# A change to a kernel

A Trainium2 kernel in Tile for eight cores. Each change is traced through the code before it is run; then its result is given, and at the end why.

## The inputs

From the reference program:

~~~python
kernel_name = 'mk_adaln_d1_jaxref_r8_43ea11'
~~~

The reference program's inputs, by name, type and shape, before any split over the cores:

~~~text
L0_attn_x: bfloat16 [4, 512, 256]
L0_attn_wq: bfloat16 [256, 256]
L0_attn_wk: bfloat16 [256, 64]
L0_attn_wv: bfloat16 [256, 64]
L0_attn_wo: bfloat16 [256, 256]
L0_ffn_gate_w: bfloat16 [16, 256]
L0_ffn_expert_up_w: bfloat16 [16, 352, 256]
L0_ffn_expert_down_w: bfloat16 [16, 256, 176]
L0_ffn_shared_up_w: bfloat16 [704, 256]
L0_ffn_shared_down_w: bfloat16 [256, 352]
L0_c: bfloat16 [4, 256]
L0_wmod: bfloat16 [256, 1536]
~~~

## The kernel

This version passes the check below.

~~~python
import contextlib
import math
import ml_dtypes
import numpy as np
import concourse.bass as bass
from concourse import mybir
from concourse.kernels.custom_comms.operand import get_peer_info
from concourse.libnrt import PhysicalAddress, logical_to_physical_core_id
ACT = mybir.ActivationFunctionType
ALU = mybir.AluOpType
AX = mybir.AxisListType
BF = mybir.dt.bfloat16
F32 = mybir.dt.float32
REPEAT = 2
GROUPS = [list(range(8))]
def input_shard_spec():
    return {
        "L0_attn_x": (("core_a", "core_b"), None, None),
        "L0_c": (("core_a", "core_b"), None),
    }
def _tables():
    f = np.arange(64)[None, :]
    p = np.arange(128)[:, None]
    masks = np.stack([2 * f + j >= p for j in range(2)]).astype(np.float32)
    ident = np.eye(128, dtype=np.float32)
    ones8 = np.zeros((128, 4, 32), np.float32)
    for i in range(4):
        ones8[:, i, 8 * i : 8 * i + 8] = 1
    key = np.arange(256)[None, :]
    caps = np.stack([np.where(key <= 2 * p + j, 3.3e38, -3.3e38) for j in range(2)]).astype(np.float32)
    b = ml_dtypes.bfloat16
    return masks.astype(b), ident.astype(b), ones8.reshape(128, 128).astype(b), caps.astype(b)
def kernel(tc, ins, outs):
    nc = tc.nc
    out = outs[0]
    x, c = ins["L0_attn_x"], ins["L0_c"]
    wq, wk, wv, wo = (ins["L0_attn_" + n] for n in ("wq", "wk", "wv", "wo"))
    gate_w, eu, ed = ins["L0_ffn_gate_w"], ins["L0_ffn_expert_up_w"], ins["L0_ffn_expert_down_w"]
    su, sd, wmod = ins["L0_ffn_shared_up_w"], ins["L0_ffn_shared_down_w"], ins["L0_wmod"]
    np_mask, np_id, np_ones8, np_cap = _tables()
    d_mask, d_id = nc.inline_tensor(np_mask, name="t_mask"), nc.inline_tensor(np_id, name="t_id")
    d_ones8 = nc.inline_tensor(np_ones8, name="t_ones")
    d_cap = nc.inline_tensor(np_cap, name="t_cap")
    with (
        tc.sbuf_pool(name="w", bufs=1) as w,
        tc.sbuf_pool(name="st", bufs=4) as st,
        tc.sbuf_pool(name="pp", bufs=8) as pp,
        tc.tile_pool(name="dp", bufs=1, space=bass.MemoryType.DRAM) as dp,
        tc.psum_pool(name="ps", bufs=3) as ps,
        tc.psum_pool(name="pm", bufs=2) as pm,
        contextlib.ExitStack() as es,
    ):
        ET = mybir.EngineType
        es.enter_context(tc.manual_schedule(engines={ET.PE, ET.Activation, ET.DVE, ET.Pool, ET.SP}))
        def S():
            return ps.tile([128, 2, 512], F32, name="s")
        def M(dt=F32):
            return pm.tile([128, 512 if dt == F32 else 1024], dt, name="m")
        xa = w.tile([128, 4, 256], BF, name="xa")
        xv = x[0].rearrange("(k p) d -> p k d", p=128)
        cT = w.tile([128, 2], BF, name="cT")
        wm = w.tile([128, 2, 1536], BF, name="wm")
        wmv = wmod[:, :].rearrange("(k p) n -> p k n", p=128)
        ident = w.tile([128, 128], BF, name="ident")
        ones8 = w.tile([128, 4, 32], BF, name="ones8")
        wqs = w.tile([128, 2, 288], BF, name="wqs")
        nc.vector.memzero(wqs[:, :, 256:288])
        wks = w.tile([128, 2, 64], BF, name="wks")
        wkp = w.tile([128, 2, 8, 32], BF, name="wkp")
        wvs = w.tile([128, 2, 64], BF, name="wvs")
        wos = w.tile([128, 2, 256], BF, name="wos")
        mask = w.tile([128, 64], BF, name="mask")
        cap = w.tile([128, 256], BF, name="cap")
        xo = w.tile([128, 2, 256], BF, name="xo")
        wdn = w.tile([128, 2, 16, 48], BF, name="wdn")
        sdn = w.tile([128, 2, 352], BF, name="sdn")
        gwT = w.tile([128, 2, 16], BF, name="gwT")
        suT = w.tile([128, 2, 704], BF, name="suT")
        euT = w.tile([128, 2, 5632], BF, name="euT")
        edT = w.tile([128, 1, 4096], BF, name="edT")
        nc.sync.dma_start(out=xa[:, 0:2], in_=xv[:, 0:2])
        nc.scalar.dma_start(out=cT[:], in_=c[0].rearrange("(k p) -> p k", p=128))
        nc.gpsimd.dma_start(out=ident[:], in_=d_id[:, :])
        nc.gpsimd.dma_start(out=ones8[:].rearrange("p a b -> p (a b)"), in_=d_ones8[:, :])
        nc.sync.dma_start(out=xa[:, 2:4], in_=xv[:, 2:4])
        nc.scalar.dma_start(out=wm[:, :, 0:512], in_=wmv[:, :, 0:512])
        nc.sync.dma_start(out=wks[:], in_=wk[:, :].rearrange("(k p) n -> p k n", p=128))
        nc.sync.dma_start(out=wqs[:, :, 0:256], in_=wq[:, :].rearrange("(k p) n -> p k n", p=128))
        nc.sync.dma_start(out=wvs[:], in_=wv[:, :].rearrange("(k p) n -> p k n", p=128))
        j = nc.sync.partition_id() % 2
        jpe = nc.tensor.partition_id() % 2
        nc.sync.dma_start(out=mask[:], in_=d_mask[bass.ds(j, 1)].squeeze(0))
        nc.sync.dma_start(out=xo[:], in_=x[0].rearrange("(t p two) d -> two p t d", two=2, p=128)[bass.ds(j, 1)].squeeze(0))
        nc.sync.dma_start(out=wm[:, :, 512:1536], in_=wmv[:, :, 512:1536])
        nc.sync.dma_start(out=wos[:], in_=wo[:, :].rearrange("(k p) n -> p k n", p=128))
        nc.sync.dma_start(out=sdn[:], in_=sd[:, :].rearrange("(k p) n -> p k n", p=128))
        for k in range(2):
            nc.sync.dma_start(out=wdn[:, k], in_=ed[:, k * 128 : (k + 1) * 128, 128:176].rearrange("e p i -> p e i"))
        nc.sync.dma_start(out=cap[:], in_=d_cap[bass.ds(j, 1)].squeeze(0))
        nc.sync.dma_start_transpose(out=gwT[:], in_=gate_w[:, :])
        nc.sync.dma_start_transpose(out=suT[:], in_=su[:, :])
        nc.sync.dma_start_transpose(out=euT[:], in_=eu[:, :, :].flatten_outer_dims())
        nc.sync.dma_start_transpose(out=edT[:], in_=ed[:, :, :].flatten_outer_dims()[:, 0:128])
        warm = w.tile([128, 512], BF, name="warm")
        nc.vector.memzero(warm[:])
        dum = w.tile([128, 2], F32, name="dum")
        nc.scalar.activation(dum[:], warm[:, 0:2], ACT.Exp)
        nc.vector.memzero(wkp[:])
        ebase = w.tile([128, 16], F32, name="ebase")
        mhalf = w.tile([128, 4], F32, name="mhalf")
        onec = w.tile([128, 1], BF, name="onec")
        nc.gpsimd.memset(onec[:], 1.0)
        gs = w.tile([128, 2, 8], F32, name="gs")
        cwb = w.tile([128, 2, 128], BF, name="cwb")
        nc.gpsimd.memset(mhalf[:], -0.5)
        nc.gpsimd.memset(ebase[:], math.e)
        nc.gpsimd.memset(gs[:], -1e30)
        nc.gpsimd.memset(cwb[:], 0.0)
        vpad = w.tile([128, 4, 8, 160], BF, name="vpad")
        nc.vector.memzero(vpad[:, 0:2].rearrange("p k g c -> p (k g c)").bitcast(F32))
        nc.gpsimd.memset(vpad[:, 2:4].rearrange("p k g c -> p (k g c)").bitcast(F32), 0.0)
        pw = M()
        def dummies(n):
            for _ in range(n):
                nc.tensor.matmul(pw[:], lhsT=warm[:, 0:128], rhs=warm[:], start=True, stop=True)
        dummies(14)
        sc = w.tile([128, 2], F32, name="sc")
        nc.scalar.activation(sc[:], cT[:], ACT.Exp, scale=-1.0)
        nc.vector.tensor_scalar_add(sc[:], sc[:], 1.0)
        nc.vector.reciprocal(sc[:], sc[:])
        scb = w.tile([128, 2, 128], BF, name="scb")
        scv = w.tile([128, 2], BF, name="scv")
        nc.vector.tensor_mul(scv[:], sc[:], cT[:])
        mods = w.tile([128, 8], F32, name="mods")
        def mod_mm(m0):
            p = M()
            for a in range(2):
                for dc in range(2):
                    for k in range(2):
                        o = (m0 + a) * 256 + dc * 128
                        nc.tensor.matmul(
                            p[:, 2 * a + dc : 2 * a + dc + 1], lhsT=wm[:, k, o : o + 128], rhs=scv[:, k : k + 1],
                            start=(k == 0), stop=(k == 1),
                        )
            return p
        def mod_evac(dst, p):
            nc.vector.tensor_copy(dst[:, 0:2], p[:, 0:2])
            nc.vector.tensor_scalar_add(dst[:, 2:4], p[:, 2:4], 1.0)
        def ln_stats(src, n):
            stt = st.tile([128, n, 6], F32, name="lnst")
            agg = st.tile([128, n, 2], F32, name="lnag")
            for b in range(n):
                nc.vector.bn_stats(out=stt[:, b], in_=src[:, b])
            for b in range(n):
                nc.vector.bn_aggr(out=agg[:, b], in_=stt[:, b])
            rs = st.tile([128, n], F32, name="lnrs")
            nc.vector.tensor_scalar_add(rs[:], agg[:, :, 1], 1e-5)
            nc.gpsimd.tensor_tensor(rs[:], rs[:], mhalf[:, 0:n], op=ALU.pow)
            return agg, rs
        def ln_norm(dst, src, n, agg, rs):
            for b in range(n):
                nc.vector.tensor_scalar(
                    dst[:, b], src[:, b], agg[:, b, 0:1], rs[:, b : b + 1], op0=ALU.subtract, op1=ALU.mult
                )
        xn = w.tile([128, 4, 256], BF, name="xn")
        hT = w.tile([128, 2, 256, 2], BF, name="hT")
        hflat = hT[:].rearrange("p c f two -> p c (f two)")
        QT = w.tile([128, 2, 2, 4, 128], BF, name="QT")
        KT = w.tile([128, 2, 512], BF, name="KT")
        def h_transpose(hf):
            if hf == 0:
                pt = ps.tile([128, 2, 1024], BF, name="s")
            else:
                pt = M(BF)[:].rearrange("p (c n) -> p c n", c=2)
            for dc in range(2):
                for kb in range(2):
                    nc.tensor.transpose(
                        pt[:, dc, kb * 128 : (kb + 1) * 128],
                        xn[:, 2 * hf + kb, dc * 128 : (dc + 1) * 128], ident[:],
                    )
            return pt
        def h_evac(hf, pt, dc, eng):
            o, i = hflat[:, dc, hf * 256 : (hf + 1) * 256], pt[:, dc, 0:256]
            if eng == "v":
                nc.vector.tensor_scalar(o, i, mods[:, 2 + dc : 3 + dc], mods[:, dc : dc + 1], op0=ALU.mult, op1=ALU.add)
            else:
                nc.scalar.activation(o, i, ACT.Identity, scale=mods[:, 2 + dc : 3 + dc], bias=mods[:, dc : dc + 1])
        def qk_mm(hf, t):
            p = S()
            for k in range(2):
                nc.tensor.matmul(
                    p[0:128, 1, 0:256], lhsT=wkp[:, k, 4 * t : 4 * t + 4].rearrange("p g d -> p (g d)")[:, 0:128],
                    rhs=hflat[:, k, hf * 256 : (hf + 1) * 256], start=(k == 0), stop=(k == 1),
                )
            for i in range(4):
                o = t * 128 + i * 8
                for k in range(2):
                    nc.tensor.matmul(
                        p[0:128, 0, i * 128 : (i + 1) * 128], lhsT=wqs[:, k, o : o + 128],
                        rhs=hT[:, k, hf * 128 : (hf + 1) * 128, bass.ds(jpe, 1)].squeeze(2),
                        start=(k == 0), stop=(k == 1),
                    )
            return p
        def kB_mm():
            p = M()
            for t in range(2):
                for k in range(2):
                    nc.tensor.matmul(
                        p[0:128, t * 256 : (t + 1) * 256],
                        lhsT=wkp[:, k, 4 * t : 4 * t + 4].rearrange("p g d -> p (g d)")[:, 0:128],
                        rhs=hflat[:, k, 256:512], start=(k == 0), stop=(k == 1),
                    )
            return lambda: nc.vector.tensor_copy(KT[0:128, :, 256:512], p[0:128].rearrange("p (t n) -> p t n", t=2))
        def qB_mm(t):
            p = M()
            for i in range(4):
                o = t * 128 + i * 8
                for k in range(2):
                    nc.tensor.matmul(
                        p[0:128, i * 128 : (i + 1) * 128], lhsT=wqs[:, k, o : o + 128],
                        rhs=hT[:, k, 128:256, bass.ds(jpe, 1)].squeeze(2), start=(k == 0), stop=(k == 1),
                    )
            return lambda: nc.vector.tensor_copy(QT[0:128, 1, t].rearrange("p i q -> p (i q)"), p[0:128])
        def k_evac(hf, t, p):
            nc.vector.tensor_copy(KT[0:128, t, hf * 256 : (hf + 1) * 256], p[0:128, 1, 0:256])
        def q_evac(hf, t, p, eng):
            f = nc.vector.tensor_copy if eng == "v" else nc.scalar.copy
            f(QT[0:128, hf, t].rearrange("p i q -> p (i q)"), p[0:128, 0])
        def v_mm(hf):
            pv = M()
            for kb in range(2):
                for k in range(2):
                    nc.tensor.matmul(
                        pv[:, kb * 64 : (kb + 1) * 64],
                        lhsT=hflat[:, k, (2 * hf + kb) * 128 : (2 * hf + kb + 1) * 128], rhs=wvs[:, k],
                        start=(k == 0), stop=(k == 1),
                    )
            return pv
        def v_evac(hf, pv):
            vc = st.tile([128, 16, 8], BF, name="vc")
            nc.vector.tensor_copy(vc[:].rearrange("p a d -> p (a d)"), pv[:, 0:128])
            nc.gpsimd.tensor_copy(
                vpad[:, 2 * hf : 2 * hf + 2].rearrange("p k g (i c) -> p (k g) i c", c=40)[:, :, :, 0:8],
                vc[:].unsqueeze(2).broadcast_to((128, 16, 4, 8)),
            )
        scale = 1.0 / math.sqrt(8)
        yT = w.tile([128, 2, 2, 128], BF, name="yT")
        def scores(hf, t, kb, mid, pre):
            nq = 64 if kb == 2 * hf + 1 else 128
            ss = []
            for rp in range(2):
                s = S()
                ss.append(s)
            for _ in range(REPEAT):
                for r in range(4):
                    nc.tensor.matmul(
                        ss[r // 2][:, r % 2, 0 : 4 * nq], lhsT=KT[32 * r : 32 * r + 32, t, kb * 128 : (kb + 1) * 128],
                        rhs=QT[32 * r : 32 * r + 32, hf, t, :, 128 - nq : 128], start=True, stop=True,
                    )
            if pre is not None:
                pre()
            res = []
            for rp in range(2):
                P = pp.tile([128, 2, 512], BF, name="P")
                nc.scalar.activation(P[:, :, 0 : 4 * nq], ss[rp][:, :, 0 : 4 * nq], ACT.Exp, scale=scale)
                if kb >= 2 * hf:
                    pd = P[:, :, 0 : 4 * nq].rearrange("p c (h q) -> p c h q", q=nq)[:, :, :, 0:64]
                    nc.vector.tensor_tensor(
                        pd, pd, mask[:].unsqueeze(1).unsqueeze(1).broadcast_to((128, 2, 4, 64)), op=ALU.mult
                    )
                res.append(P)
                if rp == 0 and mid is not None:
                    mid()
            return res
        def pv(hf, t, kb, Ps, nd, first, last):
            nq = 64 if kb == 2 * hf + 1 else 128
            for i in range(4):
                for a in range(2):
                    for r in range(4):
                        lhsT = vpad[:, kb, 4 * t + r, 32 * i : 32 * i + 32] if a == 0 else ones8[:, i]
                        nc.tensor.matmul(
                            nd[32 * r : 32 * r + 32, a * 256 + 128 - nq : a * 256 + 128], lhsT=lhsT,
                            rhs=Ps[r // 2][:, r % 2, i * nq : (i + 1) * nq],
                            start=(first and i == 0 and a == 0), stop=(last and i == 3),
                            tile_position=(0, 32 * r), skip_group_check=True,
                        )
        stray = w.tile([128, 4, 128], BF, name="stray")
        safe = w.tile([1, 2], mybir.dt.int32, name="safe")
        def check_range(hf):
            pk = M()
            for t in range(2):
                nc.tensor.matmul(pk[0:1, 0:128], lhsT=onec[:], rhs=stray[:, 2 * hf + t], start=(t == 0), stop=(t == 1))
            cnt = st.tile([1, 1], F32, name="cnt")
            nc.vector.tensor_reduce(cnt[:], pk[0:1, 0:128], axis=AX.X, op=ALU.add)
            nc.vector.tensor_scalar(safe[:, hf : hf + 1], cnt[:], 0.0, None, op0=ALU.is_equal)
        def load_ok(hf):
            return nc.values_load(
                safe[:, hf : hf + 1], min_val=0, max_val=1,
                skip_runtime_bounds_check_because="a comparison result, 0 or 1",
            )
        yrow = w.tile([128, 2, 128], BF, name="yrow")
        def safe_attention(hf, ok, more=None):
            nk = 256 * (hf + 1)
            with tc.If(ok < 1, preferred_fallthrough_block=True):
                b0 = M()
                b1 = M() if hf else b0
                sc0 = b0[:, 0:nk]
                pt = b1[:, 256 : 256 + nk // 2].bitcast(BF)
                py = b1[:, 240:248] if hf else b0[:, 400:408]
                with tc.For_i(0, 4) as i:
                    qi = st.tile([128, 2, 128], BF, name="f_q")
                    nc.vector.tensor_copy(qi[:], QT[:, hf, :, bass.ds(i, 1)].squeeze(2))
                    for t in range(2):
                        for r in range(4):
                            nc.tensor.matmul(
                                sc0, lhsT=qi[32 * r : 32 * r + 32, t],
                                rhs=KT[32 * r : 32 * r + 32, t, 0:nk], start=True, stop=True,
                            )
                            sm = st.tile([128, 512], F32, name="f_s")
                            nc.vector.tensor_tensor(sm[:, nk - 256 : nk], sc0[:, nk - 256 : nk], cap[:], op=ALU.min)
                            if hf:
                                nc.vector.tensor_copy(sm[:, 0:256], sc0[:, 0:256])
                            mx = st.tile([128, 1], F32, name="f_m")
                            nc.vector.tensor_reduce(mx[:], sm[:, 0:nk], axis=AX.X, op=ALU.max)
                            nc.vector.tensor_scalar(sm[:, 0:nk], sm[:, 0:nk], mx[:], scale, op0=ALU.subtract, op1=ALU.mult)
                            pr = st.tile([128, 512], BF, name="f_p")
                            nc.gpsimd.tensor_tensor(
                                pr[:, 0:nk], ebase[:, 0:1].broadcast_to((128, nk)), sm[:, 0:nk], op=ALU.pow
                            )
                            dn = st.tile([128, 1], F32, name="f_d")
                            nc.vector.tensor_reduce(dn[:], pr[:, 0:nk], axis=AX.X, op=ALU.add)
                            nc.vector.reciprocal(dn[:], dn[:])
                            for kb in range(nk // 128):
                                nc.tensor.transpose(
                                    pt[:, kb * 128 : (kb + 1) * 128], pr[:, kb * 128 : (kb + 1) * 128], ident[:]
                                )
                            pT = st.tile([128, 512], BF, name="f_pt")
                            nc.vector.tensor_copy(pT[:, 0:nk], pt[:, 0:nk])
                            for kb in range(nk // 128):
                                nc.tensor.matmul(
                                    py, lhsT=pT[:, kb * 128 : (kb + 1) * 128], rhs=vpad[:, kb, 4 * t + r, 0:8],
                                    start=(kb == 0), stop=(kb == nk // 128 - 1),
                                )
                            nc.vector.tensor_scalar(
                                yrow[:, t, bass.ds(32 * r + 8 * i, 8)], py, dn[:], None, op0=ALU.mult
                            )
                for t in range(2):
                    nc.tensor.transpose(pt[:, t * 128 : (t + 1) * 128], yrow[:, t], ident[:])
                nc.vector.tensor_copy(yT[:, :, hf], pt[:, 0:256].rearrange("p (t n) -> p t n", t=2))
                if more is not None:
                    more()
        def normalize(hf, t, nd):
            rec = st.tile([128, 128], F32, name="rec")
            nc.vector.reciprocal(rec[:], nd[:, 256:384])
            nc.vector.tensor_mul(yT[:, t, hf], nd[:, 0:128], rec[:])
            clip = st.tile([128, 128], F32, name="clip")
            nc.gpsimd.tensor_scalar(clip[:], rec[:], 1e-25, 1e20, op0=ALU.max, op1=ALU.min)
            nc.gpsimd.tensor_tensor(stray[:, 2 * hf + t], clip[:], rec[:], op=ALU.subtract)
        steps = []
        for hf in range(2):
            for t in range(2):
                kbs = [0, 1] if hf == 0 else [2, 3, 0, 1]
                for n, kb in enumerate(kbs):
                    steps.append((hf, t, kb, n == 0, n == len(kbs) - 1))
        state = {"pend": [], "nd": None}
        def flush_pv(keep):
            while len(state["pend"]) > keep:
                hf, t, kb, first, last, Ps = state["pend"].pop(0)
                if first:
                    state["nd"] = M()
                pv(hf, t, kb, Ps, state["nd"], first, last)
                if last:
                    normalize(hf, t, state["nd"])
        def att_step(n, mid=None, pre=None, lag=2):
            hf, t, kb, first, last = steps[n]
            state["pend"].append((hf, t, kb, first, last, scores(hf, t, kb, mid, pre)))
            flush_pv(lag)
        mods2 = w.tile([128, 4], F32, name="mods2")
        grow = w.tile([128, 2, 256], F32, name="grow")
        wdT = w.tile([128, 9, 256], BF, name="wdT")
        gtl = w.tile([128, 2, 16, 48], BF, name="gtl")
        utl = w.tile([128, 2, 16, 48], BF, name="utl")
        sel = w.tile([128, 22 * 128], BF, name="sel")
        def prep_mods():
            mod_evac(mods2, mod_mm(3))
        def prep_row(a):
            m = (2, 5)[a]
            pg = M()
            for k in range(2):
                nc.tensor.matmul(
                    pg[:, 0:256], lhsT=scb[:, k], rhs=wm[:, k, m * 256 : (m + 1) * 256], start=(k == 0), stop=(k == 1)
                )
            g = st.tile([128, 256], F32, name="gfl")
            gsg = st.tile([128, 256], F32, name="gsg")
            gab = st.tile([128, 256], F32, name="gab")
            nc.vector.tensor_copy(g[:], pg[:, 0:256])
            yield
            nc.vector.tensor_scalar(gsg[:], g[:], 0.0, 2.0, op0=ALU.is_ge, op1=ALU.mult)
            nc.vector.scalar_tensor_tensor(gab[:], g[:], -1.0, g[:], op0=ALU.mult, op1=ALU.max)
            nc.vector.tensor_scalar_max(gab[:], gab[:], 0.25)
            nc.vector.scalar_tensor_tensor(grow[:, a], gsg[:], 1.0, gab[:], op0=ALU.subtract, op1=ALU.mult)
        def prep_down(c0, eng=None):
            wf = wdn[:].rearrange("p k e i -> p k (e i)")
            n = min(4, 9 - c0)
            pw = M(BF)[:].rearrange("p (c n) -> p c n", n=256)
            for cc in range(c0, c0 + n):
                m = 96 if cc == 8 else 128
                for k in range(2):
                    srcw = wf[:, k, cc * 128 : (cc + 1) * 128] if cc < 6 else sdn[:, k, (cc - 6) * 128 : (cc - 6) * 128 + m]
                    nc.tensor.transpose(pw[0:m, cc - c0, k * 128 : (k + 1) * 128], srcw, ident[:])
            m = 96 if c0 == 8 else 128
            copy = nc.scalar.copy if eng is None else eng.tensor_copy
            return lambda: copy(wdT[0:m, c0 : c0 + n], pw[0:m, 0:n])
        def prep_pool():
            nc.gpsimd.tensor_copy(
                sel[:, 0:2048].rearrange("p (e n) -> p e n", n=128), ident[:, 0:16].unsqueeze(2).broadcast_to((128, 16, 128))
            )
            nc.gpsimd.tensor_copy(
                sel[:, 2048:2816].rearrange("p (e n) -> p e n", n=48), ident[:, 0:16].unsqueeze(2).broadcast_to((128, 16, 48))
            )
        def prep_tails():
            euv = euT[:].rearrange("p k (e i) -> p k e i", e=16)
            for k in range(2):
                nc.gpsimd.tensor_copy(gtl[:, k], euv[:, k, :, 128:176])
                nc.gpsimd.tensor_copy(utl[:, k], euv[:, k, :, 304:352])
        gtf, utf = gtl[:].rearrange("p k e i -> p k (e i)"), utl[:].rearrange("p k e i -> p k (e i)")
        x2 = w.tile([128, 2, 256], F32, name="x2")
        xn2 = w.tile([128, 2, 256], BF, name="xn2")
        h2T = w.tile([128, 2, 2, 128], BF, name="h2T")
        cwT = w.tile([128, 2, 128], BF, name="cwT")
        cwB = w.tile([128, 2, 22, 128], BF, name="cwB")
        cwD = [dp.tile([16, 128], BF, name=f"cwD{q}") for q in range(2)]
        def spread_main(q):
            nc.sync.dma_start(out=cwD[q][:], in_=cwT[0:16, q])
            nc.sync.dma_start(
                out=cwB[:, q, 0:16].rearrange("p a b -> p (a b)"),
                in_=cwD[q][:].rearrange("a b -> (a b)").unsqueeze(0).broadcast_to((128, 2048)),
            )
        def post(q):
            po = M()
            for t in range(2):
                nc.tensor.matmul(po[:, 0:256], lhsT=yT[:, t, q], rhs=wos[:, t], start=(t == 0), stop=(t == 1))
            yield
            nc.vector.tensor_mul(x2[:, q], po[:, 0:256], grow[:, 0])
            yield
            nc.vector.tensor_add(x2[:, q], x2[:, q], xo[:, q])
            yield
            stt = st.tile([128, 6], F32, name="lnst2")
            agg = st.tile([128, 2], F32, name="lnag2")
            rs = st.tile([128, 1], F32, name="lnrs2")
            nc.vector.bn_stats(out=stt[:], in_=x2[:, q])
            yield
            nc.vector.bn_aggr(out=agg[:], in_=stt[:])
            yield
            nc.vector.tensor_scalar_add(rs[:], agg[:, 1:2], 1e-5)
            nc.gpsimd.tensor_tensor(rs[:], rs[:], mhalf[:, 0:1], op=ALU.pow)
            yield
            nc.vector.tensor_scalar(xn2[:, q], x2[:, q], agg[:, 0:1], rs[:], op0=ALU.subtract, op1=ALU.mult)
            yield
            pt = M(BF)
            for dc in range(2):
                nc.tensor.transpose(pt[:, dc * 128 : (dc + 1) * 128], xn2[:, q, dc * 128 : (dc + 1) * 128], ident[:])
            yield
            for dc in range(2):
                nc.vector.tensor_scalar(
                    h2T[:, q, dc], pt[:, dc * 128 : (dc + 1) * 128], mods2[:, 2 + dc : 3 + dc], mods2[:, dc : dc + 1],
                    op0=ALU.mult, op1=ALU.add,
                )
            yield
        def gate_a(q):
            pl = M()
            for dc in range(2):
                nc.tensor.matmul(pl[:, 0:16], lhsT=h2T[:, q, dc], rhs=gwT[:, dc], start=(dc == 0), stop=(dc == 1))
            return pl
        def gate_x(q, pl):
            lg = pl[:, 0:16]
            mx = st.tile([128, 1], F32, name="mx")
            nc.vector.tensor_reduce(mx[:], lg, axis=AX.X, op=ALU.max)
            lm = st.tile([128, 16], F32, name="lm")
            nc.vector.tensor_scalar(lm[:], lg, mx[:], None, op0=ALU.subtract)
            ex = st.tile([128, 16], F32, name="ex")
            nc.gpsimd.tensor_tensor(ex[:], ebase[:], lm[:], op=ALU.pow)
            return lm, ex
        def gate_b(q, lm, ex):
            nc.vector.tensor_reduce(gs[:, q, 0:4], lm[:].rearrange("p (g e) -> p g e", g=4), axis=AX.X, op=ALU.max)
            yield
            m8 = st.tile([128, 8], F32, name="m8")
            gr = st.tile([128, 8], F32, name="gr")
            nc.vector.max(m8[:], gs[:, q])
            nc.vector.memset(m8[:, 2:8], 1.0)
            yield
            nc.vector.match_replace(gr[:], m8[:], gs[:, q], 2.0)
            yield
            nc.vector.tensor_scalar(gr[:, 0:4], gr[:, 0:4], 2.0, -1e30, op0=ALU.not_equal, op1=ALU.mult)
            yield
            msk = st.tile([128, 16], F32, name="msk")
            nc.vector.tensor_tensor(
                msk[:].rearrange("p (g e) -> p g e", g=4), gr[:, 0:4].unsqueeze(2).broadcast_to((128, 4, 4)),
                lm[:].rearrange("p (g e) -> p g e", g=4), op=ALU.add,
            )
            yield
            e8 = st.tile([128, 8], F32, name="e8")
            er = st.tile([128, 16], F32, name="er")
            nc.vector.max(e8[:], msk[:])
            nc.vector.memset(e8[:, 4:8], 1.0)
            yield
            nc.vector.match_replace(er[:], e8[:], msk[:], 2.0)
            yield
            sm = st.tile([128, 1], F32, name="sm")
            nc.vector.tensor_reduce(sm[:], ex[:], axis=AX.X, op=ALU.add)
            cw = st.tile([128, 16], F32, name="cw")
            ws = st.tile([128, 1], F32, name="ws")
            nc.vector.scalar_tensor_tensor(cw[:], er[:], 2.0, ex[:], op0=ALU.is_equal, op1=ALU.mult)
            yield
            nc.vector.tensor_reduce(ws[:], cw[:], axis=AX.X, op=ALU.add)
            yield
            nc.vector.scalar_tensor_tensor(ws[:], sm[:], 1e-20, ws[:], op0=ALU.mult, op1=ALU.add)
            yield
            nc.vector.reciprocal(ws[:], ws[:])
            yield
            nc.vector.tensor_scalar(cwb[:, q, 0:16], cw[:], ws[:], None, op0=ALU.mult)
            yield
        def gate_c(q):
            pc = M(BF)
            nc.tensor.transpose(pc[:, 0:128], cwb[:, q], ident[:])
            return lambda: nc.vector.tensor_copy(cwT[:, q], pc[:, 0:128])
        def spread(q, c0, vec=False):
            n = min(8, 22 - c0)
            pb = S()
            for cc in range(n):
                o = (c0 + cc) * 128
                nc.tensor.matmul(
                    pb[:, cc // 4, (cc % 4) * 128 : (cc % 4 + 1) * 128], lhsT=sel[:, o : o + 128], rhs=cwT[:, q],
                    start=True, stop=True,
                )
            (nc.vector.tensor_copy if vec else nc.scalar.copy)(
                cwB[:, q, c0 : c0 + n].rearrange("p a b -> p (a b)"), pb[:].rearrange("p a b -> p (a b)")[:, 0 : n * 128]
            )
        shared = [(suT, cc * 128, suT, 352 + cc * 128, wdT[: 96 if cc == 2 else 128, 6 + cc], None) for cc in range(3)]
        main = [(euT, e * 352, euT, e * 352 + 176, edT[:, 0, e * 256 : (e + 1) * 256], e) for e in range(16)]
        tail = [(gtf, cc * 128, utf, cc * 128, wdT[:, cc], 16 + cc) for cc in range(6)]
        order = [shared[2]] + shared[0:2] + main + tail
        groups = [order[0:1]] + [order[a : a + 4] for a in range(1, 25, 4)]
        mine = w.tile([128, 2, 256], BF, name="mine")
        avs, late = {}, {}
        def up(q, n, via_act=False):
            g = groups[n]
            m = 96 if len(g) == 1 else 128
            gu = S()
            for b, ch in enumerate(g):
                for a in range(2):
                    for k in range(2):
                        src, o = ch[2 * a], ch[2 * a + 1]
                        po = a * 256 + (b % 2) * 128
                        nc.tensor.matmul(
                            gu[0:m, b // 2, po : po + 128], lhsT=src[:, k, o : o + m], rhs=h2T[:, q, k],
                            start=(k == 0), stop=(k == 1),
                        )
            sg = pp.tile([128, 4, 128], BF, name="sg")
            if (q, n) not in avs:
                avs[q, n] = pp.tile([128, 4, 128], BF, name="av", bufs=14)
            av = avs[q, n]
            nb = len(g)
            hb = (nb + 1) // 2
            wd = min(nb, 2) * 128
            sgv = sg[:].rearrange("p (h b) t -> p h (b t)", h=2)
            avv = av[:].rearrange("p (h b) t -> p h (b t)", h=2)
            nc.scalar.activation(sgv[0:m, 0:hb, 0:wd], gu[0:m, 0:hb, 0:wd], ACT.Silu)
            uv = gu[0:m, 0:hb, 256 : 256 + wd]
            if via_act:
                ub = pp.tile([128, 4, 128], BF, name="ub")
                uv = ub[:].rearrange("p (h b) t -> p h (b t)", h=2)[0:m, 0:hb, 0:wd]
                nc.scalar.copy(uv, gu[0:m, 0:hb, 256 : 256 + wd])
            late[q, n] = lambda: nc.vector.tensor_mul(avv[0:m, 0:hb, 0:wd], sgv[0:m, 0:hb, 0:wd], uv)
        def gated(q, n):
            late[q, n]()
        def weigh(q, n, eng):
            g, av = groups[n], avs[q, n]
            rt = [b for b in range(len(g)) if g[b][5] is not None]
            if rt:
                b0, c0 = rt[0], g[rt[0]][5]
                eng.tensor_tensor(
                    av[:, b0 : len(g)], av[:, b0 : len(g)], cwB[:, q, c0 : c0 + len(rt)], op=ALU.mult
                )
        accs = {}
        def down(q, n, stop=False):
            if q not in accs:
                accs[q] = M()
            g = groups[n]
            m = 96 if len(g) == 1 else 128
            for b, ch in enumerate(g):
                nc.tensor.matmul(
                    accs[q][:, 0:256], lhsT=avs[q, n][0:m, b], rhs=ch[4][0:m],
                    start=(n == 0 and b == 0), stop=(stop and b == 3),
                )
        def finish(q):
            yq = st.tile([128, 256], F32, name="yq")
            nc.vector.tensor_mul(yq[:], accs[q][:, 0:256], grow[:, 1])
            nc.vector.tensor_add(mine[:, q], yq[:], x2[:, q])
        got = [w.tile([128, 8, 256], BF, name=f"got{q}") for q in range(2)]
        def collect(q):
            ov = out[:, :, :].rearrange("b (t p two) d -> t p b two d", two=2, t=2)[q]
            recv = cc.sems[q]
            for arm in tc.SwitchCoreId([mybir.EngineType.Pool], n=128):
                rank = arm.logical % 8
                cores = [
                    PhysicalAddress.from_phys(
                        logical_to_physical_core_id(arm.logical - rank + r, arm.node_id_4), node_id=arm.node_id_4
                    )
                    for r in range(8)
                ]
                if rank:
                    peer = get_peer_info(cores[rank], cores[0])
                    cc.remote_dma(
                        got[q][:, rank], mine[:, q], remote_sem=recv, pid=peer.peer_pid,
                        routing_id=peer.peer_routing_id, dma_engine_mask=peer.peer_dma_mask,
                    )
                else:
                    total = sum(get_peer_info(cores[r], cores[0]).peer_dma_mask.bit_count() for r in range(1, 8))
                    cc.wait_inc(recv, total, acquire=[got[q][:]])
            gv = got[q][:].rearrange("p (b two) d -> p b two d", two=2)
            nc.sync.dma_start(out=ov[:, 0, 0], in_=mine[:, q])
            nc.scalar.dma_start(out=ov[:, 0, 1], in_=gv[:, 0, 1])
            nc.sync.dma_start(out=ov[:, 1:4], in_=gv[:, 1:4])
        def nx(g, n):
            for _ in range(n):
                next(g, None)
        stA = ln_stats(xa[:, 0:2], 2)
        stB = ln_stats(xa[:, 2:4], 2)
        pmod = mod_mm(0)
        nc.gpsimd.tensor_copy(wkp[:, :, :, 0:8], wks[:].rearrange("p k (g d) -> p k g d", d=8))
        ln_norm(xn[:, 0:2], xa[:, 0:2], 2, *stA)
        mod_evac(mods, pmod)
        ptA = h_transpose(0)
        h_evac(0, ptA, 0, "v")
        h_evac(0, ptA, 1, "a")
        ln_norm(xn[:, 2:4], xa[:, 2:4], 2, *stB)
        pA0 = qk_mm(0, 0)
        k_evac(0, 0, pA0)
        q_evac(0, 0, pA0, "a")
        pvA = v_mm(0)
        pA1 = qk_mm(0, 1)
        v_evac(0, pvA)
        ptB = h_transpose(1)
        k_evac(0, 1, pA1)
        q_evac(0, 1, pA1, "v")
        h_evac(1, ptB, 0, "v")
        h_evac(1, ptB, 1, "v")
        nc.gpsimd.tensor_copy(scb[:], scv[:].unsqueeze(2).broadcast_to((128, 2, 128)))
        prep_pool()
        evs = []
        att_step(0, lambda: kB_mm()())
        ev = qB_mm(0)
        att_step(1)
        ev()
        pvB = v_mm(1)
        v_evac(1, pvB)
        att_step(2)
        att_step(3)
        att_step(4)
        att_step(5, lambda: qB_mm(1)())
        att_step(6)
        r0 = prep_row(0)
        att_step(7, pre=prep_mods)
        nx(r0, 1)
        att_step(8, pre=lambda: check_range(0))
        nx(r0, 1)
        ok0 = load_ok(0)
        safe_attention(0, ok0)
        prep_tails()
        for q in range(2):
            nc.gpsimd.memset(got[q][:].rearrange("p r d -> p (r d)").bitcast(F32), 0.0)
        r1 = prep_row(1)
        att_step(9)
        p0 = post(0)
        att_step(10, lag=3)
        nx(p0, 1)
        att_step(11, lag=4)
        nx(p0, 6)
        flush_pv(1)
        nx(p0, 3)
        flush_pv(0)
        gp, dv = nc.gpsimd, nc.vector
        p1 = post(1)
        up(0, 0)
        s0 = gate_x(0, gate_a(0))
        g0 = gate_b(0, *s0)
        nx(g0, 1)
        gated(0, 0)
        up(0, 1, via_act=True)
        nx(p1, 1)
        nx(g0, 1)
        nx(p1, 2)
        gated(0, 1)
        up(0, 2, via_act=True)
        nx(p1, 1)
        nx(g0, 1)
        nx(p1, 1)
        nx(g0, 1)
        nx(p1, 1)
        nx(g0, 1)
        gated(0, 2)
        up(0, 3, via_act=True)
        nx(g0, 2)
        nx(p1, 1)
        gated(0, 3)
        up(0, 4, via_act=True)
        nx(p1, 1)
        nx(g0, 1)
        nx(p1, 1)
        nx(g0, 1)
        check_range(1)
        nx(g0, 3)
        up(0, 5, via_act=True)
        ok1 = load_ok(1)
        safe_attention(1, ok1, lambda: nx(post(1), 20))
        gc = gate_c(0)
        gc()
        spread_main(0)
        s1 = gate_x(1, gate_a(1))
        g1 = gate_b(1, *s1)
        nx(g1, 1)
        gated(0, 4)
        nx(g1, 1)
        up(0, 6, via_act=True)
        nx(g1, 2)
        gated(0, 5)
        spread(0, 16)
        nx(g1, 1)
        up(1, 0)
        nx(g1, 1)
        gated(0, 6)
        cc = es.enter_context(
            tc.collective(replica_groups=GROUPS, shared_outs=[got[0][:], got[1][:]], sems=2)
        )
        cc.wait_entry_barrier(synchronizes=[got[0][:], got[1][:]])
        nx(g1, 1)
        ev0 = prep_down(8)
        ev0()
        gated(1, 0)
        up(1, 1)
        nx(r1, 1)
        gated(1, 1)
        nx(r1, 1)
        nx(g1, 20)
        ev0 = prep_down(4)
        ev0()
        up(1, 2)
        gc = gate_c(1)
        gated(1, 2)
        gc()
        spread_main(1)
        up(1, 3)
        ev0 = prep_down(0)
        ev0()
        gated(1, 3)
        up(1, 4)
        down(0, 0)
        gated(1, 4)
        weigh(0, 1, dv)
        weigh(0, 2, gp)
        weigh(0, 3, gp)
        weigh(0, 4, gp)
        up(1, 5)
        spread(1, 16)
        gated(1, 5)
        weigh(0, 5, dv)
        up(1, 6)
        down(0, 1)
        gated(1, 6)
        weigh(0, 6, dv)
        down(0, 5)
        down(0, 6)
        weigh(1, 5, dv)
        weigh(1, 6, gp)
        for n in (2, 3, 4):
            down(0, n, stop=n == 4)
        finish(0)
        collect(0)
        weigh(1, 1, dv)
        weigh(1, 2, dv)
        weigh(1, 3, dv)
        weigh(1, 4, dv)
        for n in (0, 5, 6, 1, 2, 3, 4):
            down(1, n, stop=n == 4)
        finish(1)
        collect(1)
        es.close()
~~~

## The check

Each version is built for the chip and then run in the instruction-level simulator with its race detector on. The run must end, and the outputs must be finite and agree with the reference within bounds. A version can fail by a data race, a semaphore race, a deadlock, NaN or inf, wrong values, a read of memory that it has not written, or a refusal by the build. The simulator fills memory that was never written with NaN and refuses most reads of bytes that still belong to an earlier tile. Tile gives a tile its slot at its first write; tiles of one tag take their slots in the order in which the code first writes them, while other ready work may be reordered; a deadlock over slots is found when the kernel is built.

## Change 1, to the kernel above

~~~diff
--- before.py
+++ after.py
@@ -705,82 +705,80 @@
         nx(p1, 1)
         gated(0, 3)
         up(0, 4, via_act=True)
+        nx(g0, 1)
+        up(0, 5, via_act=True)
         nx(p1, 1)
-        nx(g0, 1)
+        check_range(1)
         nx(p1, 1)
-        nx(g0, 1)
-        check_range(1)
-        nx(g0, 3)
-        up(0, 5, via_act=True)
+        nx(g0, 4)
+        up(0, 6, via_act=True)
+        gated(0, 4)
+        gc = gate_c(0)
         ok1 = load_ok(1)
         safe_attention(1, ok1, lambda: nx(post(1), 20))
-        gc = gate_c(0)
+        s1 = gate_x(1, gate_a(1))
         gc()
         spread_main(0)
-        s1 = gate_x(1, gate_a(1))
         g1 = gate_b(1, *s1)
-        nx(g1, 1)
-        gated(0, 4)
-        nx(g1, 1)
-        up(0, 6, via_act=True)
         nx(g1, 2)
         gated(0, 5)
+        nx(g1, 2)
+        up(1, 0)
         spread(0, 16)
-        nx(g1, 1)
-        up(1, 0)
-        nx(g1, 1)
         gated(0, 6)
+        nx(g1, 2)
+        up(1, 1)
         cc = es.enter_context(
             tc.collective(replica_groups=GROUPS, shared_outs=[got[0][:], got[1][:]], sems=2)
         )
         cc.wait_entry_barrier(synchronizes=[got[0][:], got[1][:]])
         nx(g1, 1)
+        gated(1, 0)
         ev0 = prep_down(8)
         ev0()
-        gated(1, 0)
-        up(1, 1)
-        nx(r1, 1)
+        up(1, 2)
         gated(1, 1)
-        nx(r1, 1)
-        nx(g1, 20)
         ev0 = prep_down(4)
         ev0()
-        up(1, 2)
+        nx(g1, 20)
+        gated(1, 2)
+        up(1, 3)
         gc = gate_c(1)
-        gated(1, 2)
         gc()
         spread_main(1)
-        up(1, 3)
-        ev0 = prep_down(0)
-        ev0()
-        gated(1, 3)
-        up(1, 4)
-        down(0, 0)
-        gated(1, 4)
+        nx(r1, 1)
         weigh(0, 1, dv)
         weigh(0, 2, gp)
         weigh(0, 3, gp)
         weigh(0, 4, gp)
+        down(0, 0)
+        gated(1, 3)
+        up(1, 4)
+        ev0 = prep_down(0)
+        ev0()
+        nx(r1, 1)
+        down(0, 1)
+        gated(1, 4)
         up(1, 5)
         spread(1, 16)
+        weigh(0, 5, dv)
         gated(1, 5)
-        weigh(0, 5, dv)
+        down(0, 2)
         up(1, 6)
-        down(0, 1)
+        weigh(0, 6, gp)
+        down(0, 3)
         gated(1, 6)
-        weigh(0, 6, dv)
+        weigh(1, 5, dv)
+        weigh(1, 6, dv)
         down(0, 5)
-        down(0, 6)
-        weigh(1, 5, dv)
-        weigh(1, 6, gp)
-        for n in (2, 3, 4):
-            down(0, n, stop=n == 4)
+        down(0, 4)
+        down(0, 6, stop=True)
+        weigh(1, 1, dv)
+        weigh(1, 2, dv)
+        weigh(1, 4, gp)
         finish(0)
         collect(0)
-        weigh(1, 1, dv)
-        weigh(1, 2, dv)
         weigh(1, 3, dv)
-        weigh(1, 4, dv)
         for n in (0, 5, 6, 1, 2, 3, 4):
             down(1, n, stop=n == 4)
         finish(1)
~~~

### Trace

**Step 1. Hunk list.** All of the diff lies in the tail of the schedule.
- Around `up(0, 4)`: `up(0, 5)` moves earlier. `nx(p1, 1)`, `check_range(1)`, `nx(p1, 1)`, `nx(g0, 4)` and `up(0, 6)` follow. This touches tags `s`, `sg`, `ub`, `av`, `m`, and `stray`, `cwb`.
- `gc = gate_c(0)` moves from after `safe_attention(1, ...)` to before `load_ok(1)`. `gc()` stays after it, now also behind `gate_x(1, gate_a(1))`. This touches tag `m` and `cwT`.
- The q=1 run: `nx(g1, ..)`, `up(1, n)`, `gated`, `spread(0, 16)`, `prep_down(8)`, `prep_down(4)` are reordered around the collective entry.
- `nx(r1, 1)` twice, later. `prep_down(0)` moves after `down(0, 0)`.
- `down(0, n)` order becomes 0, 1, 2, 3, 5, 4, 6, with `stop=True` on 6. `weigh` calls move and change engine.

**Step 2. Generator counts.** `post` has 9 yields. Before the hunk `p1` advances 1+2+1+1+1+1 = 7. The hunk gives 1 and 1, so 9, and `h2T[:, 1]` is written before `gate_a(1)`. `gate_b` has 12 yields, the last after `cwb[:, q, 0:16]` is written. `g0` has 7 at `gated(0, 3)`, then 1 and 4, giving 12. So `cwb[:, 0]` is written before the early `gate_c(0)` reads it. `g1` gets 2+2+2+1+20, which exhausts it before `gate_c(1)`. Every count agrees.

**Step 3. Tag `m` around `check_range(1)`.** The pool is `tc.psum_pool(name="pm", bufs=2)`, so two banks; `ps` takes 3 × 2 banks, and the eight banks of PSUM are used up. `p1`'s eighth advance writes `pt` (one slot). `check_range(1)` writes `pk` (the second slot), and `tensor_reduce` reads it at once. The ninth advance reads `pt`. Two live tiles in two slots: this fits. VectorE then has, in code order, the reduce, the `is_equal`, and the two `h2T` writes, none of which waits for a later tile.

**Step 4. `gate_c(0)` before the `If`.** The function does `pc = M(BF)` and `nc.tensor.transpose(pc[:, 0:128], cwb[:, q], ident[:])`. It returns a lambda; the copy `nc.vector.tensor_copy(cwT[:, q], pc[:, 0:128])` is issued only when `gc()` is called. The question is what is written to tag `m` between the two.

The order is:
1. `gc = gate_c(0)`: PE writes `pc`, taking one of two slots.
2. `load_ok(1)`: no tile.
3. `safe_attention(1, ...)`: `b0 = M()` and `b1 = M() if hf else b0`. With hf = 1 these are two separate tiles.
4. `gate_a(1)`: `pl`.
5. `gc()`: the only read of `pc`.

Inside the block, nk = 512. `sc0 = b0[:, 0:512]` is a full bank of float32. `pt = b1[:, 256:512].bitcast(BF)` and `py = b1[:, 240:248]` lie in `b1`. The first loop trip writes `sc0` by matmul, so `b0` needs a slot, and then `nc.tensor.transpose(pt[:, ...])` makes `b1`'s first write. `b0` is still live then: the next r and the next trip of `For_i` write it again, up to i = 3. So `b0` cannot give its slot to `b1`.

**Step 5. Can `pc` free its slot for `b1`?** Slots: `pc` one, `b0` the other, `b1` none. `pc` is released after its last reader, the copy at `gc()`. That copy is a VectorE instruction written after the whole `If`. `tc.manual_schedule(engines={ET.PE, ET.Activation, ET.DVE, ET.Pool, ET.SP})` names DVE, so its code order is kept, and an `If` is scheduled as a unit with nothing from outside interleaved. The block also has VectorE work that waits for the transposes into `b1`: `tensor_copy(pT[:, 0:nk], pt[:, 0:nk])`. Hence `b1`'s transpose waits for the `pc` copy, and the `pc` copy waits behind the block holding that transpose. The cycle closes.

**Step 6. Does an untaken branch avoid it?** `ok < 1` is a run-time value, but slots are given while the kernel is built, and both arms are built. The branch being rarely taken does not remove the demand for a slot. In the unchanged text `gate_c(0)` followed the block, so `pc` was not live in it. For `safe_attention(0, ok0)` hf = 0 and `b1` is `b0`, so one slot suffices.

Could `more` ease this? It runs `post(1)` at the end of the block, adding `po` and a `pt`, and both come after `b0` and `b1`. It frees nothing earlier.

**Step 7. Remaining places.**
- `up(0, 6)` before `gated(0, 4)` leaves three groups unfinished (4, 5, 6). `sg` and `ub` have 8 slots and `av` has 14 for 14 groups. With `via_act` only ScalarE reads `gu`, so the `s` slots free without VectorE.
- `down(0, 0)` needs `wdT[:, 8]`, from `prep_down(8)`. `down(0, 1)` needs columns 6 and 7, from `prep_down(4)`. `down(0, 5)` needs 0 and 1, from `prep_down(0)`, which precedes it.
- `accs[0]` holds one `m` slot from `down(0, 0)`. `prep_down(0)` uses the other and evacuates at once.
- `start` is only at n = 0, b = 0 and `stop` is at group 6, b = 3; groups 1 to 6 have four chunks each. All seven groups are summed.
- `weigh(0, 1..6)` each come before their `down`, and `weigh(1, n)` runs for 5, 6, 1, 2, 4, 3 before `down(1, ...)`. GpSimd operands are SBUF only (`av`, `cwB`), as the Trainium skill's PSUM page requires of that engine.
- `grow[:, 1]` is finished by the second `nx(r1, 1)`, before `finish(0)`.

These are clean.

**Step 8. Weighing.** The one fault is three live `m` tiles over two slots in `safe_attention(1, ...)`: `pc`, `b0`, `b1`. It does not depend on data or timing as long as VectorE's code order is kept, and it would be met while the kernel is built, ahead of any numerical result. The remaining doubt is whether the builder could hoist the `pc` copy ahead of the block, which the manual schedule speaks against. The forecast is a deadlock over the slots of tag `m`.

Verdict before the run: it deadlocks (chance of passing: 8 in 100).

### Result

The version deadlocked.

~~~text
concourse.bass_interp.DeadlockException: Deadlock detected!
Tile m_1371 (needed by I-1370, BassTileConditionalBlock from kernel.py::304) is waiting for a slot of tag 'm' (without tag= or offset=, a tile's tag is its name) of pool 'pm' (bufs=2); only 1 of that tag's slots is held (by m_1361), but this control-flow block can't start until as many are free as its body uses.
If the tiles on a line above must be live at the same time, raise bufs= for their tag or give some of them another tag.
Core 0, ins I-1593, InstMatmult from kernel.py::473 deadlocked waiting for instruction I-1590, InstTensorScalarPtr from kernel.py::465 to complete in instruction I-1593
Core 0, ins I-1593, InstMatmult from kernel.py::473 deadlocked waiting for instruction I-1588, InstMatmult from kernel.py::462 to start in instruction I-1593
Core 0, ins I-1593, InstMatmult from kernel.py::473 deadlocked waiting for instruction I-1370, BassTileConditionalBlock from kernel.py::304 to start in instruction I-1593
Core 0, ins I-1594, InstMatmult from kernel.py::473 deadlocked waiting for instruction I-1591, InstTensorScalarPtr from kernel.py::465 to complete in instruction I-1594
Core 0, ins I-1594, InstMatmult from kernel.py::473 deadlocked waiting for instruction I-1588, InstMatmult from kernel.py::462 to start in instruction I-1594
Core 0, ins I-1594, InstMatmult from kernel.py::473 deadlocked waiting for instruction I-1593, InstMatmult from kernel.py::473 to start in instruction I-1594
Core 0, ins I-1596, InstTensorReduce from kernel.py::478 deadlocked waiting for instruction I-1594, InstMatmult from kernel.py::473 to complete in instruction I-1596
Core 0, ins I-1596, InstTensorReduce from kernel.py::478 deadlocked waiting for instruction I-1588, InstMatmult from kernel.py::462 to start in instruction I-1596
Core 0, ins I-1596, InstTensorReduce from kernel.py::478 deadlocked waiting for instruction I-1370, BassTileConditionalBlock from kernel.py::304 to start in instruction I-1596
[cut]
~~~

## Trying a fix

Steps 4 and 5 found it: m_1361 is likely `pc`, the one held slot of `pm` (bufs=2), and I-1370 is the block wanting two. The printed message is cut. A repair must put `gc()` before the block; that keeps the early transpose.

~~~diff
--- before.py
+++ after.py
@@ -715,8 +715,8 @@
         gated(0, 4)
         gc = gate_c(0)
+        gc()
         ok1 = load_ok(1)
         safe_attention(1, ok1, lambda: nx(post(1), 20))
         s1 = gate_x(1, gate_a(1))
-        gc()
         spread_main(0)
         g1 = gate_b(1, *s1)
~~~

The copy into `cwT[:, 0]` now precedes the block on VectorE, so `pc` is released and both `m` slots can serve `b0` and `b1`. Its transpose waits only for `cwb`, finished by `g0`. Later, `accs[0]` leaves one slot for `prep_down(0)`, and at most two `up` tiles of q=1 plus one spread tile share three `s` slots. A fault hidden behind the deadlock remains the main risk, and a small one. Chance of passing: 88 in 100.

The patched version passed the check.

The run confirms that with `gc()` ahead of the block the kernel builds and passes; it was not run on a chip. The patch cures the fault and keeps the early `gate_c(0)`, giving up only the late place of the copy. "must put `gc()` before the block" is too strong: `gate_c(0)` after the block would also free the slot. "waits only for `cwb`" is false: the transpose also reads `ident` and follows `up(0, 6)` on PE.

## Why change 1 failed

Here the conditional block enters only when tag `m` has as many free slots as its body uses. The message states this rule. With hf = 1 the body needs both slots of `m`, and `pc` still holds one: its only reader, the copy that `gc()` issues, stands after the block in VectorE's kept order.

Before the change `gate_c(0)` itself stood after the block, so no tile written there was waiting for a reader at the block's entry.

On a chip. The build stops while the instructions are being ordered, so no program exists and nothing reaches a chip.

The trace in hindsight. Step 4 decided it, by asking what tag `m` must hold between `gate_c(0)` and `gc()`; step 5 closed the cycle through VectorE order.

One detail of step 5 is false: "`pc` one, `b0` the other, `b1` none". By the message only one slot is held and the block has not started, so `b0` holds nothing. The wait is at the block's entry, not at the first write of `b1` inside it. For the same reason "three live `m` tiles" in step 8 is false: one is live, and the block asks for two more.

The recounts hold: 9 yields in `post`, 12 in `gate_b`, two banks for `pm`. Step 8's doubt about hoisting the copy ahead of the block is settled: the build did not. Step 7 named no second fault, and the patched version, which keeps those lines, passes.

To carry over. When a change moves the write of a pooled tile ahead of a control-flow block but leaves its last reader after it, count the slots of that tag that the block's body needs together with those still held at its entry. Here two were needed and one was held, out of two.
